# A change to a kernel

A Trainium2 kernel in raw Bass. Each change is traced through the code before it is run; then its result is given, and at the end why.

## The inputs

From the reference program:

~~~python
kernel_name = 'mk_gnn_resnorm_d1_gnn_r32_950bf6'
~~~

The reference program's inputs, by name, type and shape:

~~~text
x: float32 [50000, 128]
src: int32 [50000]
dst: int32 [50000]
edge_attr_3: float32 [50000, 3]
edge_weight: float32 [50000]
L0_gnn_W_up0: float32 [32, 32]
L0_gnn_W_up1: float32 [32, 32]
L0_gnn_mlp_w0: float32 [8, 64]
L0_gnn_mlp_b0: float32 [64]
L0_gnn_mlp_w1: float32 [64, 64]
L0_gnn_mlp_b1: float32 [64]
L0_gnn_mlp_w2: float32 [64, 128]
L0_gnn_mlp_b2: float32 [128]
L0_gnn_W_out0: float32 [64, 32]
L0_gnn_W_out1: float32 [64, 32]
~~~

## The kernel

This version passes the check below. Parts that the changes do not touch are left out, as marked.

~~~python
from contextlib import ExitStack
import concourse.bass as bass
from concourse import mybir
from concourse.alu_op_type import AluOpType as ALU
F32 = mybir.dt.float32
I32 = mybir.dt.int32
ACT = mybir.ActivationFunctionType
AX_X = mybir.AxisListType.X
P = 128
N = 50000
E = 50000
D = 128
MUL = 32
NB = 8
HID = 64
AVG = 16.0
EPS = 1e-5
G = 4
ROWE = G * P
UNITS = -(-E // ROWE)
FULL = E // ROWE
TILES = UNITS * G
PAIRS = UNITS // 2
LAG = 6
RING = 4
SRING = 8
STATS_AFTER = 4
NORM_AFTER = STATS_AFTER + 1
RATE = 3 / 4
FAR = 100.0
DENSE_FROM = 4
SPARE = (G + 1) * P
MIDW = 9 * MUL
ROWS = 14
PARTS = 127
CHUNK = PARTS * ROWS
CHUNKS = N // CHUNK
REST = N - CHUNKS * CHUNK
REST_ROWS = 2
REST_PARTS = REST // REST_ROWS
PIECE = 625
PIECES = N // PIECE
PIECES_FIRST = 2
ROUNDS = 3
SSTEPS = 5 + 3 * ROUNDS
RSQRT_BITS = float(0x5f3759df)
assert UNITS % 2 == 0 and LAG <= SRING and (UNITS - 2) % SRING == 0 and UNITS <= P and FULL == UNITS - 1 and FULL >= 96
assert NORM_AFTER > STATS_AFTER and NORM_AFTER > RING // 2 and (UNITS - 2) % RING == 0 and CHUNKS % 2 == 0 and PIECES % 2 == 0 and N % PIECE == 0 and REST == REST_ROWS * REST_PARTS and REST_PARTS <= P
def bass_gnn(nc, x, src, dst, edge_vec, edge_len, W_up0, W_up1, w0, b0, w1, b1, w2, b2, W_out0, W_out1, out):
    acc = nc.dram_tensor("acc", (N + SPARE, D), F32, kind="Internal").ap()
    ctx = ExitStack()
    with ctx:
        def sb(name, shape, dt=F32):
            return ctx.enter_context(nc.sbuf_tensor(name, shape, dt))
        def psum(name, shape):
            return ctx.enter_context(nc.psum_tensor(name, shape, F32))
        def sem(name):
            return ctx.enter_context(nc.semaphore(name))
        ident = sb("ident", [P, P])
        backward = sb("backward", [P, P])
        earlier = sb("earlier", [P, P])
        dump_row = sb("dump_row", [P, G], I32)
        dump_rowf = sb("dump_rowf", [P, G])
        zeros = sb("zeros", [P, SPARE // P, D])
        minus_k = sb("minus_k", [P, NB])
        up_raw = sb("up_raw", [P, D])
        up = sb("up", [P, D])
# ... lines 68 to 84 left out
        high_raw = sb("high_raw", [UNITS, G])
        low = sb("low", [1, UNITS, G])
        high = sb("high", [1, UNITS, G])
        meet = sb("meet", [1, UNITS, G * (G - 1) // 2])
        meet_too = sb("meet_too", [1, UNITS, G * (G - 1) // 2])
        piece_int = sb("piece_int", [1, UNITS], I32)
        pieces = sb("pieces", [1, UNITS])
        meet_unit = sb("meet_unit", [1, UNITS])
        by_index = sb("by_index", [1, PAIRS])
        scatter_orders = sb("scatter_orders", [1, UNITS], I32)
        least = [sb(f"least{k}", [1, 2 * P]) for k in range(2)]
        final_int = sb("final_int", [1, PAIRS], I32)
# ... lines 97 to 131 left out
        total = sb("total", [P, 4, ROWS, D])
        normed = sb("normed", [P, 2, ROWS, D])
        stats = sb("stats", [P, ROWS, 6])
        mean = sb("mean", [P, ROWS])
        half_gap = sb("half_gap", [P, ROWS])
        gap_sq = sb("gap_sq", [P, ROWS])
        var = sb("var", [P, ROWS])
        bits = sb("bits", [P, ROWS], I32)
        rstd = sb("rstd", [P, 2, ROWS])
        shift = sb("shift", [P, 2, ROWS])
# ... lines 142 to 160 left out
        spare_rows = sem("spare_rows")
# ... lines 162 to 169 left out
        weights = sem("weights")
        zeroed = sem("zeroed")
        index_in = sem("index_in")
        pool_passed = sem("pool_passed")
        sp_passed = sem("sp_passed")
        gathered = [sem(f"gathered{b}") for b in range(2)]
        basis_staged = sem("basis_staged")
        basisT_ps = sem("basisT_ps")
        senderT_ps = sem("senderT_ps")
# ... lines 179 to 197 left out
        sum_ready = [sem(f"sum_ready{r}") for r in range(2)]
        msg_ps = sem("msg_ps")
        msg_ready = sem("msg_ready")
        scattered = [[sem(f"scattered{b}_{i}") for i in range(G)] for b in range(2)]
        total_in = [sem(f"total_in{b}") for b in range(2)]
        stat_step = sem("stat_step")
        shift_ready = sem("shift_ready")
        stats_ready = sem("stats_ready")
        normed_ready = sem("normed_ready")
        stored = [sem(f"stored{b}") for b in range(2)]
        block = ctx.enter_context(nc.Block())
        WEIGHT_DMAS = 1 + 3 + G + 2 + 2 + 4 + 1 + 4
        def load_edges(engine, arrays):
            for to, v, w in arrays:
                flat = v if w == 1 else v.rearrange("e c -> (e c)")
                rows = to[:, :, :].rearrange("r q p -> r (q p)") if w == 1 else to[:, :, :, :].rearrange("r q p c -> r (q p c)")
                engine.dma_start(rows[0:96, :], flat[0:96 * ROWE * w].rearrange("(r e) -> r e", r=96)
                                 ).then_inc(edges_in, 16)
            engine.wait_ge(cleared, 4)
            for to, v, w in arrays:
                flat = v if w == 1 else v.rearrange("e c -> (e c)")
                rows = to[:, :, :].rearrange("r q p -> r (q p)") if w == 1 else to[:, :, :, :].rearrange("r q p c -> r (q p c)")
                for r0, r1 in ((96, FULL), (FULL, UNITS)):
                    n = (min(E, r1 * ROWE) - r0 * ROWE) * w
                    engine.dma_start(rows[r0:r1, 0:n // (r1 - r0)],
                                     flat[r0 * ROWE * w:r0 * ROWE * w + n].rearrange("(r e) -> r e", r=r1 - r0)
                                     ).then_inc(edges_in, 16)
        def column(v):
            return v.rearrange("(k a) -> k a", a=1)
        def wide(a, axis, n):
            a = a.unsqueeze(axis)
            shape = list(a.shape)
            shape[axis] = n
            return a.broadcast_to(shape)
        def turns(a, w):
            return a.rearrange("p (j w) (q r) -> p w q j r", w=2, r=2)[:, w]
        def row_tiles(a, w):
            return a[:, w:w + 3:2, 0:UNITS].rearrange("p q (j r) -> p q j r", r=2)
        @block.sync
        def _(sp):
            load_edges(sp, [(dst_raw, dst, 1), (vec_raw, edge_vec, 3)])
            sp.wait_ge(zeroed, 1)
            sp.dma_start(acc[N:N + SPARE, :].rearrange("(p k) d -> p k d", p=P), zeros[:, :, :]).then_inc(spare_rows, 16)
            def copy(h, b, waits=True):
                if waits:
                    sp.wait_ge(acc_init[b], 16 * h)
                    sp.sem_inc(sp_passed, 1)
                rows = bass.ds(N - PIECE - (2 * h + b) * PIECE, PIECE)
                to, of = (a[rows, :].rearrange("n d -> (n d)").rearrange("(p f) -> p f", p=P) for a in (acc, x))
                sp.dma_start(to, of).then_inc(acc_init[b], 16)
            for k in range(PIECES_FIRST):
                copy(k // 2, k % 2, waits=k >= 2)
            sp.wait_ge(consts, 1)
            sp.dma_start(up_raw[0:MUL, 0:MUL], W_up0).then_inc(loaded, 16)
            for c in range(3):
                rows = up_raw[MUL + c:MUL + c + 3 * (MUL - 1) + 1:3, MUL * (c + 1):MUL * (c + 2)]
                sp.dma_start(rows, W_up1).then_inc(loaded, 16)
            for i in range(G):
                sp.dma_start(mlp0_raw[NB * i:NB * (i + 1), i // 2, HID * (i % 2):HID * (i % 2 + 1)], w0
# ... lines 257 to 272 left out
            for b in range(2):
                sp.wait_ge(acc_init[b], 16 * (PIECES // 2))
            sp.wait_ge(tables, 1)
            def load(h, b):
                c = 2 * h + b
                sp.wait_ge(stats_ready, c + 1)
                sp.wait_ge(normed_ready, c + 1)
                sp.dma_start(total[0:PARTS, bass.ds(2 * (h % 2) + b, 1), :, :].rearrange("p b r d -> p (b r d)"),
                             acc[bass.ds(N - CHUNK - c * CHUNK, CHUNK), :].rearrange("(p r) d -> p (r d)", p=PARTS)
                             ).then_inc(total_in[b], 16)
            def landed(j):
                for i in range(G):
                    sp.wait_ge(scattered[1][i], 16 * j + 16)
            def store(h, b):
                c = 2 * h + b
                sp.wait_ge(normed_ready, c + 5)
                sp.sem_inc(sp_passed, 1)
                sp.dma_start(out[bass.ds(N - CHUNK - c * CHUNK, CHUNK), :].rearrange("(p r) d -> p (r d)", p=PARTS),
                             normed[0:PARTS, b, :, :].rearrange("p r d -> p (r d)")).then_inc(stored[b], 16)
            def orders_of(at):
                order = sp.value_load(dense_orders[0:1, bass.ds(at, 1)], min_val=0, max_val=2 * CHUNKS - 2)
                return [(order // 4, b, (order // 2 if b else order) % 2) for b in range(2)]
            def pair(j, stores=True):
                if stores:
                    for h, b, now in orders_of(j + 1):
                        with sp.If(now):
                            store(h, b)
                for h, b, now in orders_of(j + NORM_AFTER):
                    with sp.If(now):
                        landed(j)
                        load(h, b)
# ... lines 304 to 309 left out
            with sp.If(done % 2):
                load(half, 1)
            with sp.If(CHUNKS // 2 - (done + 1) // 2):
                with sp.Fori((done + 1) // 2, CHUNKS // 2) as h:
                    for b in range(2):
                        load(h, b)
            sp.wait_ge(stats_ready, CHUNKS + 1)
            sp.wait_ge(normed_ready, CHUNKS + 1)
            sp.dma_start(total[0:REST_PARTS, CHUNKS % 4, 0:REST_ROWS, :].rearrange("p r d -> p (r d)"),
                         acc[0:REST, :].rearrange("(p r) d -> p (r d)", p=REST_PARTS)).then_inc(total_in[0], 16)
            for b in range(2):
                sp.wait_ge(stored[b], 16 * (CHUNKS // 2 + 2 - b))
        @block.gpsimd
        def _(pool):
# ... lines 324 to 336 left out
            pool.iota(by_index[:, :], [[1, PAIRS]], base=0, channel_multiplier=0,
                      allow_small_or_imprecise_dtypes=True)
            pool.memset(final[:, :], 0.0)
            pool.memset(dense_orders[:, :], 0)
            for a in least:
                pool.memset(a[:, :], float(N))
            pool.memset(earlier[:, :], 1.0).then_inc(consts, 1)
            pool.wait_ge(consts, 2)
# ... lines 345 to 347 left out
                               base=1 - UNITS, pattern=[[1, P]], channel_multiplier=1).then_inc(consts, 1)
            pool.affine_select(out=earlier[:, :], in_=earlier[:, :], compare_op=ALU.is_gt, fill=0.0,
                               base=0, pattern=[[-1, P]], channel_multiplier=1).then_inc(consts, 1)
            def gathers(u):
                if u >= 2:
                    pool.wait_ge(gathered[u % 2], 16 * G * (u // 2))
                if u >= SRING:
                    pool.wait_ge(senderT_ps, u - SRING + 1)
                for i in range(G):
                    pool.indirect_dma_start(sender[:, u % SRING, i, :], None, x,
                                            bass.IndirectOffsetOnAxis(ap=index[:, u, 0, i:i + 1], axis=0)
                                            ).then_inc(gathered[u % 2], 16)
            def scatters(v):
                c = v % 2
                order = pool.value_load(scatter_orders[0:1, v:v + 1], min_val=2, max_val=2 * PIECES - 1)
                pool.wait_ge(acc_init[0], 16 * (order // 4) + 16)
                pool.wait_ge(acc_init[1], 16 * ((order + 2) // 4))
                meets = order % 2
                pool.wait_ge(rows_ready, v + 1)
                pool.wait_ge(msg_ready, v + 1)
                if v >= 1:
                    for i in range(G):
                        pool.wait_ge(scattered[1 - c][i], 16 * ((v + 1) // 2))
                for i in range(G):
                    if i >= 1:
                        if v >= 2:
                            pool.wait_ge(scattered[c][i - 1], 16 * (v // 2) + 16 * meets)
                        else:
                            pool.wait_ge(scattered[c][i - 1], 16)
                    pool.sem_inc(pool_passed, 1)
                    pool.indirect_dma_start(acc, bass.IndirectOffsetOnAxis(ap=index[:, v, 1, i:i + 1], axis=0),
                                            msg[:, v % RING, i, :], None, compute_op=ALU.add
                                            ).then_inc(scattered[c][i], 16)
            pool.wait_ge(index_in, 1)
            for u in range(LAG):
                gathers(u)
            pool.wait_ge(spare_rows, 16)
            pool.wait_ge(scatter_tables, 1)
            for v in range(UNITS):
                if v + LAG < UNITS:
                    gathers(v + LAG)
                scatters(v)
        @block.tensor
        def _(pe):
# ... lines 392 to 412 left out
            def turn(u, k):
# ... lines 414 to 420 left out
                for i in range(G):
                    mm = pe.transpose(ps_dst[:, i, :], dst_now[:, b, i:i + 1].broadcast_to([P, P]), ident[:, :])
                mm.then_inc(dst_ps, 1)
                pe.wait_ge(gathered[b], u * (16 * G // 2) + 16 * G - 16 * G * b // 2)
                if k >= 1:
                    pe.wait_ge(senderT_ready, u)
                for i in range(G):
                    mm = pe.transpose(ps_sT[:, P * i:P * (i + 1)], sender[:, k % SRING, i, :], ident[:, :])
                mm.then_inc(senderT_ps, 1)
            def hidden0(u, k):
                b = k % 2
                pe.wait_ge(basisT_ready, u + 1)
                for q in range(2):
                    mm = pe.matmul(ps_hid[:, q, :], mlp0[:, q, :], basisT[:, b, :], start=True, stop=True)
                mm.then_inc(hid0_ps, 1)
            def hidden1(u, k):
                pe.wait_ge(hid0_ready, u + 1)
                pe.matmul(ps_hid[:, 2:4, :], mlp1[:, :], hid0[:, k % 2, :], start=True, stop=True
                          ).then_inc(hid1_ps, 1)
            def project_up(u, k):
                b = k % 2
                pe.wait_ge(senderT_ready, u + 1)
                if k >= 1:
                    pe.wait_ge(up_used, u)
                for i in range(G):
                    mm = pe.matmul(ps_up[:, i, :], senderT[:, b, P * i:P * (i + 1)], up[:, :], start=True, stop=True)
                mm.then_inc(up_ps, 1)
            def radial(u, k):
                b = k % 2
                pe.wait_ge(hid1_ready, u + 1)
                for i in range(G):
                    mm = pe.matmul(ps_wts[:, i, :], hid1[:, b, P * (i // 2):P * (i // 2 + 1)], mlp2[:, i % 2, :],
                                   start=True, stop=True)
                mm.then_inc(wts_ps, 1)
            def sums(v, k, r):
                b = k % 2
                if r == 0:
                    pe.wait_ge(mid_ready, v + 1)
                if k >= 1:
                    pe.wait_ge(sum_ready[r], v)
                for i in range(2):
                    for h in range(2):
                        mm = pe.matmul(ps_sum[r][:, i, h, :], mid[:, b, 2 * r + i, P * h:P * (h + 1)],
                                       same[:, b, 2 * r + i, :], start=True, stop=True)
                mm.then_inc(sum_ps[r], 1)
            def project_out(v, k):
                b = k % 2
                if k >= 1:
                    pe.wait_ge(msg_ready, v)
                for i in range(G):
                    if i % 2 == 0:
                        pe.wait_ge(sum_ready[i // 2], v + 1)
                    for h in range(2):
                        mm = pe.matmul(ps_msg[:, i, 2 * MUL * h:2 * MUL * (h + 1)], sumT[:, b, i, h, :],
                                       outw[:, h, :], start=True, stop=True)
                mm.then_inc(msg_ps, 1)
            def unit(u, k, following=True, tail=False):
                if not tail:
                    hidden0(u, k)
# ... lines 480 to 499 left out
            unit(UNITS - 1, UNITS - 1, following=False)
            unit(UNITS, UNITS, tail=True)
        @block.scalar
        def _(act):
            load_edges(act, [(src_raw, src, 1), (len_raw, edge_len, 1)])
            for b in range(2):
                act.dma_start(start[:, b:b + 1], column(b0)).then_inc(stored[b], 16)
            len_units = len_all[:, :].rearrange("p (v i) -> p v i", i=G)
            vec_units = vec_all[:, :, :].rearrange("p (v i) c -> p v i c", i=G)
            for k, (a, to) in enumerate([(ps_len, len_units)] + [(ps_vec[c], vec_units[:, :, :, c]) for c in range(3)]):
                act.wait_ge(planes, 3 + k)
                for w in range(2):
                    mm = act.copy(turns(to, w), row_tiles(a, w))
                mm.then_inc(act_planes, 1)
            act.wait_ge(dve_pre, 3)
# ... lines 515 to 518 left out
            act.wait_ge(act_pre, 1)
            act.activation(basis_all[:, :, :], basis_all[:, :, :], ACT.Exp, scale=-0.5).then_inc(act_pre, 1)
            act.wait_ge(dve_pre, 5)
            act.activation(norm[:, :], norm[:, :], ACT.Sqrt).then_inc(act_pre, 1)
# ... lines 523 to 532 left out
            def stage(u, k):
                b = k % 2
                act.copy(basis[:, b, :].rearrange("p (i k) -> p i k", k=NB), basis_all[:, bass.ds(u * G, G), :])
                act.copy(dst_now[:, b, :], dst_all[:, bass.ds(u, 1), :].rearrange("p v i -> p (v i)")
                         ).then_inc(basis_staged, 1)
            def sums_out(v, k, r):
                b = k % 2
                act.wait_ge(sum_ps[r], v + 1)
                act.copy(sumT[:, b, 2 * r:2 * r + 2, :, :], ps_sum[r][:, :, :, :]).then_inc(sum_ready[r], 1)
            def msg_out(v, k):
                b = k % 2
                act.wait_ge(msg_ps, v + 1)
                slot = bass.ds(v % RING, 1)
                if k >= RING:
                    for i in range(G):
                        act.wait_ge(scattered[b][i], 8 * (v - b) - 8 * RING + 16)
                act.copy(msg[:, slot, :, 0:MUL].rearrange("p s i k -> p (s i) k"), ps_msg[:, :, 0:MUL])
                act.copy(msg[:, slot, :, MUL:D].rearrange("p s i (k c) -> p (s i) c k", c=3),
                         ps_msg[:, :, MUL:D].rearrange("p i (c k) -> p i c k", c=3)).then_inc(msg_ready, 1)
            def turned(u, k, stage_next=True):
                b = k % 2
                act.wait_ge(basisT_ps, u + 1)
                act.copy(basisT[:, b, :], ps_hid[0:G * NB, 2, :]).then_inc(basisT_ready, 1)
                act.wait_ge(senderT_ps, u + 1)
                act.copy(senderT[:, b, :], ps_sT[:, :]).then_inc(senderT_ready, 1)
                if stage_next:
                    stage(u + 2, k)
            def silu0(u, k):
                act.wait_ge(hid0_ps, u + 1)
                act.activation(hid0[:, k % 2, :], ps_hid[:, 0:2, :].rearrange("p q e -> p (q e)"), ACT.Silu,
                               bias=bias0[:, :]).then_inc(hid0_ready, 1)
            def unit(u, k, tail=False, meanwhile=None):
                b = k % 2
                if not tail:
# ... lines 567 to 569 left out
                if not tail:
                    act.wait_ge(hid1_ps, u + 1)
                    act.activation(hid1[:, b, :], ps_hid[:, 2:4, :].rearrange("p q e -> p (q e)"), ACT.Silu,
                                   bias=bias1[:, :]).then_inc(hid1_ready, 1)
                if k >= 1:
                    sums_out(u - 1, k - 1, 1)
# ... lines 576 to 582 left out
            act.wait_ge(act_pre, 2)
            act.sem_inc(stats_ready, 2)
            act.sem_inc(normed_ready, 4)
            def normalise(h, b, part, rows=ROWS, parts=PARTS, store=False):
                c = 2 * h + b
                if part == 0:
                    act.wait_ge(shift_ready, c + 1)
                    act.wait_ge(stored[b], 16 * h + 16)
                quarter = bass.ds(2 * (h % 2) + b, 1)
                half = (rows + 1) // 2
                for r in (range(half, rows) if part else range(half)):
                    mm = act.activation(normed[0:parts, b, r, :],
                                        total[0:parts, quarter, r, :].rearrange("p b d -> p (b d)"), ACT.Identity,
                                        scale=rstd[0:parts, b, r:r + 1], bias=shift[0:parts, b, r:r + 1])
                if part == 0:
                    return
                mm.then_inc(normed_ready, 1)
                if not store:
                    return
                act.wait_ge(normed_ready, c + 5)
                to = out[bass.ds(N - CHUNK - c * CHUNK, CHUNK) if rows == ROWS else slice(0, REST), :]
                act.dma_start(to.rearrange("(p r) d -> p (r d)", p=parts),
                              normed[0:parts, b, 0:rows, :].rearrange("p r d -> p (r d)")).then_inc(stored[b], 16)
            def pair(j, k):
                order = act.value_load(dense_orders[0:1, bass.ds(j, 1)], min_val=0, max_val=2 * CHUNKS - 2)
                for part in range(2):
                    def dense():
                        for b in range(2):
                            with act.If((order // 2 if b else order) % 2):
                                normalise(order // 4, b, part)
                    unit(2 * j + part, k + part, meanwhile=dense)
# ... lines 614 to 627 left out
            with act.If(done % 2):
                for part in range(2):
                    normalise(half, 1, part, store=True)
            with act.If(CHUNKS // 2 - (done + 1) // 2):
                with act.Fori((done + 1) // 2, CHUNKS // 2) as h:
                    for b in range(2):
                        for part in range(2):
                            normalise(h, b, part, store=True)
            for part in range(2):
                normalise(CHUNKS // 2, 0, part, REST_ROWS, REST_PARTS, store=True)
        @block.vector
        def _(dve):
            dve.memset(zeros[:, :, :], 0.0).then_inc(zeroed, 1)
            dve.wait_ge(edges_in, 16 * 12)
            dve.tensor_copy(src_rawf[:, :, :], src_raw[:, :, :])
            dve.tensor_copy(dst_rawf[:, :, :], dst_raw[:, :, :]).then_inc(edges_f32, 1)
            dve.wait_ge(edges_f32, 1)
            dve.tensor_reduce(low_raw[:, :], dst_rawf[:, :, :], AX_X, ALU.min).then_inc(tile_ends, 1)
            dve.tensor_reduce(high_raw[:, :], dst_rawf[:, :, :], AX_X, ALU.max).then_inc(tile_ends, 1)
            dve.wait_ge(planes, 1)
            for w in range(2):
# ... lines 649 to 666 left out
            dve.wait_ge(act_planes, 4)
            dve.tensor_scalar(len_clip[:, :], len_all[:, :], 0.0, 1.0, ALU.max, ALU.min).then_inc(dve_pre, 1)
            dve.tensor_scalar(beyond[:, :], len_all[:, :], 1.0, FAR, ALU.is_gt, ALU.mult).then_inc(dve_pre, 1)
            dve.wait_ge(dve_pre, 2)
            dve.tensor_tensor(len_clip[:, :], len_clip[:, :], beyond[:, :], ALU.add).then_inc(dve_pre, 1)
            dve.tensor_tensor(vec_sq[:, :, :], vec_all[:, :, :], vec_all[:, :, :], ALU.mult).then_inc(dve_pre, 1)
            dve.wait_ge(dve_pre, 4)
            dve.tensor_reduce(norm[:, :], vec_sq[:, :, :], AX_X, ALU.add).then_inc(dve_pre, 1)
            def directions():
                dve.wait_ge(act_pre, 3)
                dve.tensor_scalar(norm[:, :], norm[:, :], 1e-12, None, ALU.add).then_inc(dve_pre, 1)
                dve.wait_ge(dve_pre, 6)
                dve.reciprocal(norm[:, :], norm[:, :]).then_inc(dve_pre, 1)
                dve.wait_ge(dve_pre, 7)
                dve.tensor_tensor(vec_all[:, :, :], vec_all[:, :, :], wide(norm[:, :], 2, 3), ALU.mult
                                  ).then_inc(directions_ready, 1)
                dve.wait_ge(directions_ready, 1)
            steps = [0]
            def link(ins):
                steps[0] += 1
                ins.then_inc(table_step, 1)
                dve.wait_ge(table_step, steps[0])
            def make_scatter_orders():
                at = 0
                for apart in range(1, G):
                    n = G - apart
                    dve.tensor_tensor(meet[:, :, at:at + n], high[:, :, 0:n], low[:, :, apart:G], ALU.is_ge)
                    mm = dve.tensor_tensor(meet_too[:, :, at:at + n], high[:, :, apart:G], low[:, :, 0:n], ALU.is_ge)
                    at += n
                link(mm)
                link(dve.tensor_tensor(meet[:, :, :], meet[:, :, :], meet_too[:, :, :], ALU.mult))
                link(dve.tensor_reduce(meet_unit[:, :], meet[:, :, :], AX_X, ALU.max))
                link(dve.tensor_reduce(pieces[:, :], high[:, :, :], AX_X, ALU.max))
                link(dve.tensor_scalar(piece_int[:, :], pieces[:, :], -(PIECE - 1) / 2, 1.0 / PIECE, ALU.add, ALU.mult))
                link(dve.tensor_copy(pieces[:, :], piece_int[:, :]))
                link(dve.tensor_scalar(pieces[:, :], pieces[:, :], 1.0, float(PIECES - 1), ALU.max, ALU.min))
                dve.scalar_tensor_tensor(out=scatter_orders[:, :], in0=pieces[:, :], scalar=2.0, in1=meet_unit[:, :],
                                         op0=ALU.mult, op1=ALU.add).then_inc(scatter_tables, 1)
            def make_dense_orders():
                link(dve.tensor_reduce(least[0][:, 0:UNITS], low[:, :, :], AX_X, ALU.min))
# ... lines 707 to 710 left out
                while reach < UNITS:
                    link(dve.tensor_tensor(least[1 - now][:, 0:UNITS], least[now][:, 0:UNITS],
                                           least[now][:, reach:UNITS + reach], ALU.min))
                    now, reach = 1 - now, 2 * reach
                by_pair = least[now][:, 0:UNITS].rearrange("p (j b) -> p j b", b=2)[:, :, 1]
                link(dve.tensor_scalar(final_int[:, :], by_pair, -(CHUNK - 1) / 2, 1.0 / CHUNK, ALU.add, ALU.mult))
                link(dve.tensor_copy(rising[:, :], final_int[:, :]))
                link(dve.tensor_scalar(rising[:, :], rising[:, :], float(CHUNKS), None, ALU.min))
                link(dve.memset(rising[:, 0:DENSE_FROM], 0.0))
                link(dve.scalar_tensor_tensor(out=least[0][:, P:P + PAIRS], in0=by_index[:, :], scalar=-RATE,
                                              in1=rising[:, :], op0=ALU.mult, op1=ALU.add))
                now, reach = 0, 1
                while reach < PAIRS:
# ... lines 724 to 743 left out
                dve.scalar_tensor_tensor(out=dense_orders[:, NORM_AFTER:NORM_AFTER + PAIRS], in0=half_chunk[:, :],
                                         scalar=4.0, in1=fresh[:, :], op0=ALU.mult, op1=ALU.add).then_inc(tables, 1)
                dve.wait_ge(tables, 1)
            make_scatter_orders()
            dve.wait_ge(loaded, 16 * WEIGHT_DMAS)
            def equal_receivers(u, k):
                b = k % 2
                dst_col = dst_all[:, bass.ds(u, 1), :].rearrange("p v i -> p (v i)")
                dve.wait_ge(dst_ps, u + 1)
                if k >= 2:
                    dve.wait_ge(sum_ps[1], u - 1)
                dve.tensor_tensor(same[:, b, :, :], ps_dst[:, :, :], wide(dst_col, 2, P), ALU.is_equal
                                  ).then_inc(same_ready, 1)
                dve.wait_ge(same_ready, u + 1)
                for i in range(G):
                    mm = dve.tensor_tensor_reduce(junk[:, b, i, :], same[:, b, i, :], earlier[:, :], 1.0, 0.0,
                                                  ALU.mult, ALU.add, count[:, b, i:i + 1])
                mm.then_inc(counted, 1)
            def receiver_rows(u, k, step):
# ... lines 763 to 768 left out
                else:
                    dve.wait_ge(rowf_ready, u + 1)
                    dve.tensor_tensor(index[:, bass.ds(u, 1), 1, :].rearrange("p s i -> p (s i)"),
                                      rowf[:, b, :], dst_all[:, bass.ds(u, 1), :].rearrange("p v i -> p (v i)"),
                                      ALU.add).then_inc(rows_ready, 1)
            def products(u, k):
                b = k % 2
                y = vec_all[:, bass.ds(u * G, G), :]
                w, md = wts[:, b, :, :], mid[:, b, :, :]
                s, v = ps_up[:, :, 0:MUL], ps_up[:, :, MUL:D].rearrange("p i (c k) -> p i c k", c=3)
                pairs = md[:, :, 0:8 * MUL].rearrange("p i (c k) -> p i c k", c=4)
                pj = proj[:, b, :, :].rearrange("p i (c k) -> p i c k", c=3)
                dve.wait_ge(up_ps, u + 1)
                dve.tensor_tensor(pj, v, wide(y, 3, MUL), ALU.mult).then_inc(dve_step, 1)
                receiver_rows(u, k, 0)
                dve.wait_ge(dve_step, 2 * u + 1)
                dve.tensor_reduce(dot[:, b, :, :], pj.rearrange("p i c k -> p i k c"), AX_X, ALU.add
                                  ).then_inc(dve_step_dot, 1)
                receiver_rows(u, k, 1)
                dve.wait_ge(wts_ps, u + 1)
                dve.tensor_tensor(w, ps_wts[:, :, :], wide(bias2[:, :], 1, G), ALU.add).then_inc(wts_ready, 1)
                dve.wait_ge(wts_ready, u + 1)
                dve.tensor_tensor(md[:, :, 8 * MUL:9 * MUL], w[:, :, MUL:2 * MUL], s, ALU.mult
                                  ).then_inc(dve_step, 1)
                dve.tensor_tensor(md[:, :, 0:MUL], w[:, :, 0:MUL], s, ALU.mult)
                dve.tensor_tensor(pairs[:, :, 1:4, MUL:2 * MUL], v, wide(w[:, :, 2 * MUL:3 * MUL], 2, 3), ALU.mult
                                  ).then_inc(up_used, 1)
                dve.wait_ge(dve_step, 2 * u + 2)
                dve.tensor_tensor(pairs[:, :, 1:4, 0:MUL], wide(md[:, :, 8 * MUL:9 * MUL], 2, 3), wide(y, 3, MUL),
                                  ALU.mult)
                dve.wait_ge(dve_step_dot, u + 1)
                dve.tensor_tensor(md[:, :, MUL:2 * MUL], w[:, :, 3 * MUL:D], dot[:, b, :, :], ALU.mult
                                  ).then_inc(mid_ready, 1)
            def unit(u, k, following=True):
                products(u, k)
                if following:
                    equal_receivers(u + 1, k + 1)
            def moments(h, b, rows=ROWS, parts=PARTS):
                c = 2 * h + b
                quarter = bass.ds(2 * (h % 2) + b, 1)
                dve.wait_ge(total_in[b], 16 * h + 16)
                for r in range(rows):
                    mm = dve.bn_stats(stats[0:parts, r, :], total[0:parts, quarter, r, :].rearrange("p b d -> p (b d)"))
                mm.then_inc(stats_ready, 1)
            def statistics(h, b, rows=ROWS, parts=PARTS):
                c = 2 * h + b
                st = stats[0:parts, 0:rows, :]
                mn, hg, gs = (a[0:parts, 0:rows] for a in (mean, half_gap, gap_sq))
                vr, rs, sh, bt = (a for a in (var[0:parts, 0:rows], rstd[0:parts, b, 0:rows],
                                              shift[0:parts, b, 0:rows], bits[0:parts, 0:rows]))
                step = SSTEPS * c
                dve.wait_ge(stats_ready, c + 3)
                dve.tensor_tensor(mn, st[:, :, 1], st[:, :, 4], ALU.add)
                dve.tensor_tensor(vr, st[:, :, 2], st[:, :, 5], ALU.add)
                dve.tensor_tensor(hg, st[:, :, 1], st[:, :, 4], ALU.subtract).then_inc(stat_step, 1)
                dve.wait_ge(stat_step, step + 1)
                dve.scalar_tensor_tensor(out=gs, in0=hg, scalar=0.25, in1=hg, op0=ALU.mult, op1=ALU.mult)
                dve.tensor_scalar(vr, vr, 1.0 / D, EPS, ALU.mult, ALU.add).then_inc(stat_step, 1)
                dve.wait_ge(stat_step, step + 2)
                dve.tensor_tensor(vr, vr, gs, ALU.add).then_inc(stat_step, 1)
                dve.wait_ge(stat_step, step + 3)
                dve.tensor_scalar(bt, vr.bitcast(I32), 1, None, ALU.logical_shift_right).then_inc(stat_step, 1)
                dve.wait_ge(stat_step, step + 4)
                dve.wait_ge(normed_ready, c + 3)
                dve.tensor_scalar(rs.bitcast(I32), bt, -1.0, RSQRT_BITS, ALU.mult, ALU.add).then_inc(stat_step, 1)
                for k in range(ROUNDS):
                    dve.wait_ge(stat_step, step + 5 + 3 * k)
                    dve.tensor_tensor(gs, rs, rs, ALU.mult).then_inc(stat_step, 1)
                    dve.wait_ge(stat_step, step + 6 + 3 * k)
                    dve.scalar_tensor_tensor(out=gs, in0=gs, scalar=-0.5, in1=vr, op0=ALU.mult, op1=ALU.mult
                                             ).then_inc(stat_step, 1)
                    dve.wait_ge(stat_step, step + 7 + 3 * k)
                    dve.scalar_tensor_tensor(out=rs, in0=gs, scalar=1.5, in1=rs, op0=ALU.add, op1=ALU.mult
                                             ).then_inc(stat_step, 1)
                dve.wait_ge(stat_step, step + SSTEPS)
                dve.scalar_tensor_tensor(out=sh, in0=mn, scalar=-0.5, in1=rs, op0=ALU.mult, op1=ALU.mult
                                         ).then_inc(shift_ready, 1)
            def pair(j, k, last=False):
                order = dve.value_load(dense_orders[0:1, bass.ds(j + NORM_AFTER - STATS_AFTER, 1)], min_val=0,
                                       max_val=2 * CHUNKS - 2)
                for part in range(2):
                    unit(2 * j + part, k + part, following=part == 0 or not last)
                    for b in range(2):
                        with dve.If((order // 2 if b else order) % 2):
                            (statistics if part else moments)(order // 4, b)
# ... lines 854 to 863 left out
            with dve.If(done % 2):
                moments(half, 1)
                statistics(half, 1)
            with dve.If(CHUNKS // 2 - (done + 1) // 2):
                with dve.Fori((done + 1) // 2, CHUNKS // 2) as h:
                    for b in range(2):
                        moments(h, b)
                        statistics(h, b)
            moments(CHUNKS // 2, 0, REST_ROWS, REST_PARTS)
            statistics(CHUNKS // 2, 0, REST_ROWS, REST_PARTS)
_INS = ['x', 'src', 'dst', 'edge_attr_3', 'edge_weight', 'L0_gnn_W_up0', 'L0_gnn_W_up1', 'L0_gnn_mlp_w0',
        'L0_gnn_mlp_b0', 'L0_gnn_mlp_w1', 'L0_gnn_mlp_b1', 'L0_gnn_mlp_w2', 'L0_gnn_mlp_b2', 'L0_gnn_W_out0',
        'L0_gnn_W_out1']
def kernel(**inputs):
# ... lines 878 to 883 left out
    for name in _INS:
        a = _np.ascontiguousarray(inputs[name])
        arrays[f"in_{name}_dram"] = a
        args.append(nc.dram_tensor(f"in_{name}_dram", a.shape, _mybir.dt.from_np(a.dtype), kind="ExternalInput").ap())
    args.append(nc.dram_tensor("out_0_dram", (N, D), F32, kind="ExternalOutput").ap())
# ... lines 889 to 892 left out
~~~

## The check

Each version is built for the chip and then run in the instruction-level simulator with its race detector on. The run must end, and the outputs must be finite and agree with the reference within bounds. A version can fail by a data race, a semaphore race, a deadlock, NaN or inf, wrong values, a read of memory that it has not written, or a refusal by the build. The simulator fills memory that was never written with NaN and refuses most reads of bytes that still belong to an earlier tile. The race detector takes semaphore waits and drains, with what follows from them, as order. Queue order serves between TensorE's matmuls and transposes, except in the row-tile case below; on another engine it does not order a compute instruction's write after an earlier compute instruction's read, whatever the distance. It also counts as data races, when nothing orders them, two engines on one PSUM bank and 32-partition quadrant, reads included; two matmuls from different row tiles of one tiling mode into one bank and quadrant; and two Pool instructions in which different Q7 cores both read or both write the same 16 partitions, the cores being counted from each operand's start partition. A wait on an engine's compute instruction covers its earlier compute instructions. Most reads of SBUF or PSUM bytes last written under another tensor's name are refused, padding included.

## Change 1, to the kernel above

~~~diff
--- before.py
+++ after.py
@@ -31,13 +31,12 @@
 DENSE_FROM = 4
 SPARE = (G + 1) * P
 MIDW = 9 * MUL
-ROWS = 14
-PARTS = 127
-CHUNK = PARTS * ROWS
-CHUNKS = N // CHUNK
-REST = N - CHUNKS * CHUNK
+ROWS = 13
+CHUNK = P * ROWS
+STEP = CHUNK - 6
+CHUNKS = 30
 REST_ROWS = 2
-REST_PARTS = REST // REST_ROWS
+REST = P * REST_ROWS
 PIECE = 625
 PIECES = N // PIECE
 PIECES_FIRST = 2
@@ -45,7 +44,7 @@
 SSTEPS = 5 + 3 * ROUNDS
 RSQRT_BITS = float(0x5f3759df)
 assert UNITS % 2 == 0 and LAG <= SRING and (UNITS - 2) % SRING == 0 and UNITS <= P and FULL == UNITS - 1 and FULL >= 96
-assert NORM_AFTER > STATS_AFTER and NORM_AFTER > RING // 2 and (UNITS - 2) % RING == 0 and CHUNKS % 2 == 0 and PIECES % 2 == 0 and N % PIECE == 0 and REST == REST_ROWS * REST_PARTS and REST_PARTS <= P
+assert NORM_AFTER > STATS_AFTER and NORM_AFTER > RING // 2 and (UNITS - 2) % RING == 0 and CHUNKS % 2 == 0 and PIECES % 2 == 0 and N % PIECE == 0 and N - CHUNK - (CHUNKS - 1) * STEP in range(REST + 1)
 def bass_gnn(nc, x, src, dst, edge_vec, edge_len, W_up0, W_up1, w0, b0, w1, b1, w2, b2, W_out0, W_out1, out):
     acc = nc.dram_tensor("acc", (N + SPARE, D), F32, kind="Internal").ap()
     ctx = ExitStack()
@@ -85,8 +84,8 @@
         high_raw = sb("high_raw", [UNITS, G])
         low = sb("low", [1, UNITS, G])
         high = sb("high", [1, UNITS, G])
-        meet = sb("meet", [1, UNITS, G * (G - 1) // 2])
-        meet_too = sb("meet_too", [1, UNITS, G * (G - 1) // 2])
+        meet = sb("meet", [1, 2, TILES])
+        meet_too = sb("meet_too", [1, 2, TILES])
         piece_int = sb("piece_int", [1, UNITS], I32)
         pieces = sb("pieces", [1, UNITS])
         meet_unit = sb("meet_unit", [1, UNITS])
@@ -172,7 +171,7 @@
         index_in = sem("index_in")
         pool_passed = sem("pool_passed")
         sp_passed = sem("sp_passed")
-        gathered = [sem(f"gathered{b}") for b in range(2)]
+        gathered = [[sem(f"gathered{b}_{i}") for i in range(G)] for b in range(2)]
         basis_staged = sem("basis_staged")
         basisT_ps = sem("basisT_ps")
         senderT_ps = sem("senderT_ps")
@@ -198,7 +197,7 @@
         sum_ready = [sem(f"sum_ready{r}") for r in range(2)]
         msg_ps = sem("msg_ps")
         msg_ready = sem("msg_ready")
-        scattered = [[sem(f"scattered{b}_{i}") for i in range(G)] for b in range(2)]
+        slot_done = [[sem(f"slot_done{b}_{i}") for i in range(G)] for b in range(2)]
         total_in = [sem(f"total_in{b}") for b in range(2)]
         stat_step = sem("stat_step")
         shift_ready = sem("shift_ready")
@@ -230,7 +229,7 @@
             shape[axis] = n
             return a.broadcast_to(shape)
         def turns(a, w):
-            return a.rearrange("p (j w) (q r) -> p w q j r", w=2, r=2)[:, w]
+            return a.rearrange("p (j w) (r q) -> p w q j r", w=2, r=2)[:, w]
         def row_tiles(a, w):
             return a[:, w:w + 3:2, 0:UNITS].rearrange("p q (j r) -> p q j r", r=2)
         @block.sync
@@ -277,18 +276,19 @@
                 c = 2 * h + b
                 sp.wait_ge(stats_ready, c + 1)
                 sp.wait_ge(normed_ready, c + 1)
-                sp.dma_start(total[0:PARTS, bass.ds(2 * (h % 2) + b, 1), :, :].rearrange("p b r d -> p (b r d)"),
-                             acc[bass.ds(N - CHUNK - c * CHUNK, CHUNK), :].rearrange("(p r) d -> p (r d)", p=PARTS)
+                sp.dma_start(total[:, bass.ds(2 * (h % 2) + b, 1), :, :].rearrange("p b r d -> p (b r d)"),
+                             acc[bass.ds(N - CHUNK - c * STEP, CHUNK), :].rearrange("(p r) d -> p (r d)", p=P)
                              ).then_inc(total_in[b], 16)
             def landed(j):
                 for i in range(G):
-                    sp.wait_ge(scattered[1][i], 16 * j + 16)
+                    sp.wait_ge(slot_done[1][i], 16 * j + 32)
             def store(h, b):
                 c = 2 * h + b
                 sp.wait_ge(normed_ready, c + 5)
+                sp.wait_ge(stored[1 - b], 16 * h + 16 + 16 * b)
                 sp.sem_inc(sp_passed, 1)
-                sp.dma_start(out[bass.ds(N - CHUNK - c * CHUNK, CHUNK), :].rearrange("(p r) d -> p (r d)", p=PARTS),
-                             normed[0:PARTS, b, :, :].rearrange("p r d -> p (r d)")).then_inc(stored[b], 16)
+                sp.dma_start(out[bass.ds(N - CHUNK - c * STEP, CHUNK), :].rearrange("(p r) d -> p (r d)", p=P),
+                             normed[:, b, :, :].rearrange("p r d -> p (r d)")).then_inc(stored[b], 16)
             def orders_of(at):
                 order = sp.value_load(dense_orders[0:1, bass.ds(at, 1)], min_val=0, max_val=2 * CHUNKS - 2)
                 return [(order // 4, b, (order // 2 if b else order) % 2) for b in range(2)]
@@ -315,8 +315,8 @@
                         load(h, b)
             sp.wait_ge(stats_ready, CHUNKS + 1)
             sp.wait_ge(normed_ready, CHUNKS + 1)
-            sp.dma_start(total[0:REST_PARTS, CHUNKS % 4, 0:REST_ROWS, :].rearrange("p r d -> p (r d)"),
-                         acc[0:REST, :].rearrange("(p r) d -> p (r d)", p=REST_PARTS)).then_inc(total_in[0], 16)
+            sp.dma_start(total[:, CHUNKS % 4, 0:REST_ROWS, :].rearrange("p r d -> p (r d)"),
+                         acc[0:REST, :].rearrange("(p r) d -> p (r d)", p=P)).then_inc(total_in[0], 16)
             for b in range(2):
                 sp.wait_ge(stored[b], 16 * (CHUNKS // 2 + 2 - b))
         @block.gpsimd
@@ -338,6 +338,7 @@
                       allow_small_or_imprecise_dtypes=True)
             pool.memset(final[:, :], 0.0)
             pool.memset(dense_orders[:, :], 0)
+            pool.memset(meet[:, :, :], 0.0)
             for a in least:
                 pool.memset(a[:, :], float(N))
             pool.memset(earlier[:, :], 1.0).then_inc(consts, 1)
@@ -348,36 +349,38 @@
                                base=1 - UNITS, pattern=[[1, P]], channel_multiplier=1).then_inc(consts, 1)
             pool.affine_select(out=earlier[:, :], in_=earlier[:, :], compare_op=ALU.is_gt, fill=0.0,
                                base=0, pattern=[[-1, P]], channel_multiplier=1).then_inc(consts, 1)
+            def landed(n):
+                return slot_done[n // G % 2][n % G], 16 * (n // G // 2) + 32
+            def here(u, i):
+                return (slot_done[u][i], 16) if u < 2 else (gathered[u % 2][i], 16 * (u // 2))
             def gathers(u):
-                if u >= 2:
-                    pool.wait_ge(gathered[u % 2], 16 * G * (u // 2))
                 if u >= SRING:
                     pool.wait_ge(senderT_ps, u - SRING + 1)
                 for i in range(G):
+                    if u >= 1:
+                        pool.wait_ge(*here(u - 1, i))
                     pool.indirect_dma_start(sender[:, u % SRING, i, :], None, x,
                                             bass.IndirectOffsetOnAxis(ap=index[:, u, 0, i:i + 1], axis=0)
-                                            ).then_inc(gathered[u % 2], 16)
+                                            ).then_inc(here(u, i)[0], 16)
             def scatters(v):
-                c = v % 2
                 order = pool.value_load(scatter_orders[0:1, v:v + 1], min_val=2, max_val=2 * PIECES - 1)
                 pool.wait_ge(acc_init[0], 16 * (order // 4) + 16)
                 pool.wait_ge(acc_init[1], 16 * ((order + 2) // 4))
                 meets = order % 2
                 pool.wait_ge(rows_ready, v + 1)
                 pool.wait_ge(msg_ready, v + 1)
-                if v >= 1:
-                    for i in range(G):
-                        pool.wait_ge(scattered[1 - c][i], 16 * ((v + 1) // 2))
                 for i in range(G):
-                    if i >= 1:
-                        if v >= 2:
-                            pool.wait_ge(scattered[c][i - 1], 16 * (v // 2) + 16 * meets)
-                        else:
-                            pool.wait_ge(scattered[c][i - 1], 16)
+                    n = G * v + i
+                    if n >= 3:
+                        pool.wait_ge(*landed(n - 3))
+                    for of in (n - 2, n - 1) if i == 0 else (n - 1,):
+                        if of >= 0:
+                            to, count_after = landed(of)
+                            pool.wait_ge(to, count_after - 16 + 16 * meets)
                     pool.sem_inc(pool_passed, 1)
                     pool.indirect_dma_start(acc, bass.IndirectOffsetOnAxis(ap=index[:, v, 1, i:i + 1], axis=0),
                                             msg[:, v % RING, i, :], None, compute_op=ALU.add
-                                            ).then_inc(scattered[c][i], 16)
+                                            ).then_inc(slot_done[v % 2][i], 16)
             pool.wait_ge(index_in, 1)
             for u in range(LAG):
                 gathers(u)
@@ -421,10 +424,13 @@
                 for i in range(G):
                     mm = pe.transpose(ps_dst[:, i, :], dst_now[:, b, i:i + 1].broadcast_to([P, P]), ident[:, :])
                 mm.then_inc(dst_ps, 1)
-                pe.wait_ge(gathered[b], u * (16 * G // 2) + 16 * G - 16 * G * b // 2)
                 if k >= 1:
                     pe.wait_ge(senderT_ready, u)
                 for i in range(G):
+                    if k < 2:
+                        pe.wait_ge(slot_done[b][i], 16)
+                    else:
+                        pe.wait_ge(gathered[b][i], 8 * (u - b))
                     mm = pe.transpose(ps_sT[:, P * i:P * (i + 1)], sender[:, k % SRING, i, :], ident[:, :])
                 mm.then_inc(senderT_ps, 1)
             def hidden0(u, k):
@@ -545,7 +551,7 @@
                 slot = bass.ds(v % RING, 1)
                 if k >= RING:
                     for i in range(G):
-                        act.wait_ge(scattered[b][i], 8 * (v - b) - 8 * RING + 16)
+                        act.wait_ge(slot_done[b][i], 8 * (v - b) - 8 * RING + 32)
                 act.copy(msg[:, slot, :, 0:MUL].rearrange("p s i k -> p (s i) k"), ps_msg[:, :, 0:MUL])
                 act.copy(msg[:, slot, :, MUL:D].rearrange("p s i (k c) -> p (s i) c k", c=3),
                          ps_msg[:, :, MUL:D].rearrange("p i (c k) -> p i c k", c=3)).then_inc(msg_ready, 1)
@@ -583,7 +589,7 @@
             act.wait_ge(act_pre, 2)
             act.sem_inc(stats_ready, 2)
             act.sem_inc(normed_ready, 4)
-            def normalise(h, b, part, rows=ROWS, parts=PARTS, store=False):
+            def normalise(h, b, part, rows=ROWS, store=False):
                 c = 2 * h + b
                 if part == 0:
                     act.wait_ge(shift_ready, c + 1)
@@ -591,18 +597,19 @@
                 quarter = bass.ds(2 * (h % 2) + b, 1)
                 half = (rows + 1) // 2
                 for r in (range(half, rows) if part else range(half)):
-                    mm = act.activation(normed[0:parts, b, r, :],
-                                        total[0:parts, quarter, r, :].rearrange("p b d -> p (b d)"), ACT.Identity,
-                                        scale=rstd[0:parts, b, r:r + 1], bias=shift[0:parts, b, r:r + 1])
+                    mm = act.activation(normed[:, b, r, :],
+                                        total[:, quarter, r, :].rearrange("p b d -> p (b d)"), ACT.Identity,
+                                        scale=rstd[:, b, r:r + 1], bias=shift[:, b, r:r + 1])
                 if part == 0:
                     return
                 mm.then_inc(normed_ready, 1)
                 if not store:
                     return
                 act.wait_ge(normed_ready, c + 5)
-                to = out[bass.ds(N - CHUNK - c * CHUNK, CHUNK) if rows == ROWS else slice(0, REST), :]
-                act.dma_start(to.rearrange("(p r) d -> p (r d)", p=parts),
-                              normed[0:parts, b, 0:rows, :].rearrange("p r d -> p (r d)")).then_inc(stored[b], 16)
+                act.wait_ge(stored[1 - b], 16 * h + 16 + 16 * b)
+                to = out[bass.ds(N - CHUNK - c * STEP, CHUNK) if rows == ROWS else slice(0, REST), :]
+                act.dma_start(to.rearrange("(p r) d -> p (r d)", p=P),
+                              normed[:, b, 0:rows, :].rearrange("p r d -> p (r d)")).then_inc(stored[b], 16)
             def pair(j, k):
                 order = act.value_load(dense_orders[0:1, bass.ds(j, 1)], min_val=0, max_val=2 * CHUNKS - 2)
                 for part in range(2):
@@ -634,7 +641,7 @@
                         for part in range(2):
                             normalise(h, b, part, store=True)
             for part in range(2):
-                normalise(CHUNKS // 2, 0, part, REST_ROWS, REST_PARTS, store=True)
+                normalise(CHUNKS // 2, 0, part, REST_ROWS, store=True)
         @block.vector
         def _(dve):
             dve.memset(zeros[:, :, :], 0.0).then_inc(zeroed, 1)
@@ -687,15 +694,18 @@
                 ins.then_inc(table_step, 1)
                 dve.wait_ge(table_step, steps[0])
             def make_scatter_orders():
-                at = 0
-                for apart in range(1, G):
-                    n = G - apart
-                    dve.tensor_tensor(meet[:, :, at:at + n], high[:, :, 0:n], low[:, :, apart:G], ALU.is_ge)
-                    mm = dve.tensor_tensor(meet_too[:, :, at:at + n], high[:, :, apart:G], low[:, :, 0:n], ALU.is_ge)
-                    at += n
+                lo, hi = (a[:, :, :].rearrange("p v i -> p (v i)") for a in (low, high))
+                for apart in range(1, 3):
+                    n = TILES - apart
+                    dve.tensor_tensor(meet[:, apart - 1, apart:TILES], hi[:, 0:n], lo[:, apart:TILES], ALU.is_ge)
+                    mm = dve.tensor_tensor(meet_too[:, apart - 1, apart:TILES], hi[:, apart:TILES], lo[:, 0:n], ALU.is_ge)
                 link(mm)
-                link(dve.tensor_tensor(meet[:, :, :], meet[:, :, :], meet_too[:, :, :], ALU.mult))
-                link(dve.tensor_reduce(meet_unit[:, :], meet[:, :, :], AX_X, ALU.max))
+                for apart in range(1, 3):
+                    mm = dve.tensor_tensor(meet[:, apart - 1, apart:TILES], meet[:, apart - 1, apart:TILES],
+                                           meet_too[:, apart - 1, apart:TILES], ALU.mult)
+                link(mm)
+                link(dve.tensor_tensor(meet[:, 0, :], meet[:, 0, :], meet[:, 1, :], ALU.max))
+                link(dve.tensor_reduce(meet_unit[:, :], meet[:, 0, :].rearrange("p (v i) -> p v i", i=G), AX_X, ALU.max))
                 link(dve.tensor_reduce(pieces[:, :], high[:, :, :], AX_X, ALU.max))
                 link(dve.tensor_scalar(piece_int[:, :], pieces[:, :], -(PIECE - 1) / 2, 1.0 / PIECE, ALU.add, ALU.mult))
                 link(dve.tensor_copy(pieces[:, :], piece_int[:, :]))
@@ -713,7 +723,7 @@
                                            least[now][:, reach:UNITS + reach], ALU.min))
                     now, reach = 1 - now, 2 * reach
                 by_pair = least[now][:, 0:UNITS].rearrange("p (j b) -> p j b", b=2)[:, :, 1]
-                link(dve.tensor_scalar(final_int[:, :], by_pair, -(CHUNK - 1) / 2, 1.0 / CHUNK, ALU.add, ALU.mult))
+                link(dve.tensor_scalar(final_int[:, :], by_pair, -(STEP - 1) / 2 - (CHUNK - STEP), 1.0 / STEP, ALU.add, ALU.mult))
                 link(dve.tensor_copy(rising[:, :], final_int[:, :]))
                 link(dve.tensor_scalar(rising[:, :], rising[:, :], float(CHUNKS), None, ALU.min))
                 link(dve.memset(rising[:, 0:DENSE_FROM], 0.0))
@@ -803,19 +813,18 @@
                 products(u, k)
                 if following:
                     equal_receivers(u + 1, k + 1)
-            def moments(h, b, rows=ROWS, parts=PARTS):
+            def moments(h, b, rows=ROWS):
                 c = 2 * h + b
                 quarter = bass.ds(2 * (h % 2) + b, 1)
                 dve.wait_ge(total_in[b], 16 * h + 16)
                 for r in range(rows):
-                    mm = dve.bn_stats(stats[0:parts, r, :], total[0:parts, quarter, r, :].rearrange("p b d -> p (b d)"))
+                    mm = dve.bn_stats(stats[:, r, :], total[:, quarter, r, :].rearrange("p b d -> p (b d)"))
                 mm.then_inc(stats_ready, 1)
-            def statistics(h, b, rows=ROWS, parts=PARTS):
+            def statistics(h, b, rows=ROWS):
                 c = 2 * h + b
-                st = stats[0:parts, 0:rows, :]
-                mn, hg, gs = (a[0:parts, 0:rows] for a in (mean, half_gap, gap_sq))
-                vr, rs, sh, bt = (a for a in (var[0:parts, 0:rows], rstd[0:parts, b, 0:rows],
-                                              shift[0:parts, b, 0:rows], bits[0:parts, 0:rows]))
+                st = stats[:, 0:rows, :]
+                mn, hg, gs, vr, bt = (a[:, 0:rows] for a in (mean, half_gap, gap_sq, var, bits))
+                rs, sh = (a[:, b, 0:rows] for a in (rstd, shift))
                 step = SSTEPS * c
                 dve.wait_ge(stats_ready, c + 3)
                 dve.tensor_tensor(mn, st[:, :, 1], st[:, :, 4], ALU.add)
@@ -869,8 +878,8 @@
                     for b in range(2):
                         moments(h, b)
                         statistics(h, b)
-            moments(CHUNKS // 2, 0, REST_ROWS, REST_PARTS)
-            statistics(CHUNKS // 2, 0, REST_ROWS, REST_PARTS)
+            moments(CHUNKS // 2, 0, REST_ROWS)
+            statistics(CHUNKS // 2, 0, REST_ROWS)
 _INS = ['x', 'src', 'dst', 'edge_attr_3', 'edge_weight', 'L0_gnn_W_up0', 'L0_gnn_W_up1', 'L0_gnn_mlp_w0',
         'L0_gnn_mlp_b0', 'L0_gnn_mlp_w1', 'L0_gnn_mlp_b1', 'L0_gnn_mlp_w2', 'L0_gnn_mlp_b2', 'L0_gnn_W_out0',
         'L0_gnn_W_out1']
~~~

### Trace

1. Hunks in order.
 - Constants: `ROWS` 13, `CHUNK` = 1664, `STEP` = 1658, `CHUNKS` 30, `REST` 256; `PARTS` and `REST_PARTS` go; the assert changes.
 - `meet`, `meet_too` become `[1, 2, TILES]`.
 - `gathered` becomes one semaphore per parity and tile; `scattered` becomes `slot_done`.
 - `turns`: `(q r)` becomes `(r q)`, so tile order inside a unit changes.
 - SP `load`, `landed`, `store`, rest load: 128 partitions, new row starts, a new `stored[1 - b]` wait.
 - Pool: memset of `meet`; helpers `landed`, `here`; new waits in `gathers` and `scatters`.
 - PE `turn`: a wait per tile.
 - ACT: `msg_out` count; `normalise` on 128 partitions, with the new store wait.
 - DVE: meet table over neighbouring tiles; `by_pair` rounding; `moments` and `statistics` on 128 partitions.

2. Sizes. UNITS = 98, TILES = 392. 50000 - 1664 - 29*1658 = 254, inside `range(REST + 1)`. Chunk 29 starts at row 254 and the rest covers 0..255, so every row is covered. `total` shrinks by 4*128*4 = 2048 B and `normed` by 1024 B per partition; the two meet tensors grow by 784 B each. Space falls.

3. Do overlapping stores to `out` race? Neighbouring chunks share 6 rows. `stored[b]` starts at 16 from the `start` loads and stands at 16h+32 after chunk (h, b). For b=0 the predecessor is (h-1, 1): count 16h+16, the value waited for. For b=1 it is (h, 0): 16h+32, also matched. At h=0, b=0 the wait is `stored[1]` >= 16, met by the bias load. The rest, h=15, waits `stored[1]` >= 256 = 16+15*16. ACT's tail uses the same formula, so the change of issuer is covered. Each `stored[b]` has one DMA in flight, since `normalise` part 0 waits for 16h+16 first. The final SP wait, b=0: 16*17, matches 1+16 increments; b=1: 16*16, matches 1+15. Ordered.

4. Rest slot: `CHUNKS % 4` = 2, and `quarter` for h=15, b=0 is 2*(1)+0 = 2. `stats_ready` and `normed_ready` >= 31 equal c+1 for c=30. They match.

5. Chunk readiness. In the coordinate that runs down from the top row, chunk c needs c*1658+1664 <= M, giving floor((M-6)/1658) chunks. The code rounds (M - 828.5 - 6)/1658; with remainder 0 to 1657 the fraction runs from -0.4997 to 0.4997, so rounding is the floor, and fp32 error near 30 is far below the 0.0003 margin. What of M < 6? It rounds to -1, where the old formula gave 0 for nonnegative M. `rising[:, 0:DENSE_FROM]` is zeroed, so early pairs are covered; for later pairs M < 6 needs receivers far out of order, or thousands of them in the top six rows. Lines of `make_dense_orders` that could clamp it are left out, and no printed line shows such input. This remains a small doubt. `max_val` 58 = 4*14+2 fits one chunk per pair, as RATE 3/4 implies.

6. Gathers. `here(u, i)` is `slot_done[u][i]`, 16 for u<2; u=2 gives `gathered[0][i]`, 16; u=97 gives `gathered[1][i]`, 768. Gather (u, i) waits for (u-1, i), which itself waited for (u-2, i), so each semaphore has one gather in flight. PE's `8 * (u - b)` is 16 at u=2 and u=3, 768 at u=97. The `sender` slot still waits on `senderT_ps`. PE's k in its loop is in left-out lines; k at least 2 beyond the first two turns is needed for this branch, and `turn` already distinguishes k by the same convention.

7. Can a scatter satisfy PE's `slot_done[b][i]` >= 16 for k<2? Scatter v waits `msg_ready` v+1, which follows PE's transposes of unit v through senderT, up and mid. PE has passed the wait by then. Pool has also seen each first gather land: `gathers(1)` waits on unit 0, `gathers(2)` on unit 1, both before any scatter. No semaphore race.

8. Scatters. `landed(n)` is `slot_done[n // 4 % 2][n % 4]`, 16*(n//8)+32. For n=0: 32 = gather 16 + scatter 16. For n=391: 16*48+32 = 800 = 16+49*16. Tile n always waits for n-3; n-4 and older landed through earlier issues. So n, n-1, n-2 may be in flight, with different i, hence different `dump_row` columns. With `meets` 1, i=0 waits for n-2 and n-1, and each later tile for n-1, so n-2 was waited for one tile earlier. With `meets` 0 the count is 16 lower, already reached by the previous use of that semaphore; at n=1 that is 16, met by the gather.

9. Does the removed all-of-previous-unit wait leave a cross-unit conflict? Tile 4v against 4v-1 and 4v-2 is what the new meet table tests: `hi[n-apart] >= lo[n]` and the reverse, apart 1 and 2, in flat tile order. Farther tiles have landed. Correctness needs `low`/`high` laid out in the same i order as `index`. Their writing lines are left out; `turns` is shared and changed at its definition, so arrays going through it stay consistent.

10. SP's `landed(j)` waits `slot_done[1][i]` >= 16j+32, exactly unit 2j+1. Unit 2j: tile 8j+7 was issued after waits for 8j+4, and 8j+6 waited for 8j+3, so all of unit 2j is covered. ACT's `msg_out`: 8(v-b)-32+32 for v=4 is 32, unit 0's scatter; for v=97 it is 768 = unit 93's 16*46+32. Right slot release.

11. Meet table initialisation. Before the max, `meet[0, 0]` and `meet[1, 0:2]` are written only by the Pool memset, which precedes `memset(earlier...).then_inc(consts, 1)`. DVE gets `low` and `high` through PE transposes needing `backward`, after consts; the PE waits are left out. `meet_too` is read only from `apart` on, all written. Both multiplications write separate rows, and `link(mm)` covers the earlier one. The max reads fully written rows; the reduce sees `[1, 98, 4]`. All operands are SBUF on partition 0, legal for VectorE.

12. `turns`: the result is still `p q j r`; only strides of q and r swap, matching `row_tiles` in shape. Membership of a unit is unchanged; dst, len and vec move together.

13. Deadlock? `gathers` waits only on earlier gathers and PE; `scatters` on earlier scatters, `msg_ready` and `acc_init`; ACT on unit v-4's scatters. SP's new store wait is on a store it issued earlier. No cycle appears.

14. Weighing: no fault follows from printed lines. The riskiest new access is an accumulating scatter of unit v while tiles of unit v-1 are in flight, closed by `pool.wait_ge(*landed(n - 3))` together with the `meets` wait on n-2 and n-1; the Trainium skill's DMA page warns that overlapping accumulates in flight lose additions, and these waits keep them apart. Residual doubt lies in the left-out order of `low`/`high` and the -1 of step 5. The forecast is a pass.

Verdict before the run: it passes the check (chance of passing: 85 in 100).

### Result

The version passed the check.

## Why change 1 passed

A near version failed with a semaphore race:

~~~text
SemaphoreRace: Pool (I-589) waits for semaphore $125 gathered0 >= 16, which can be met by Pool (I-577) (incremented it to 16) and also by Pool (I-586) (incremented it to 64): on hardware the wait may pass after either.
~~~

From that version to this one (the hunks that bear on the fault; 10 others are left out):

~~~diff
--- before.py
+++ after.py
@@ -172,5 +172,5 @@
         pool_passed = sem("pool_passed")
         sp_passed = sem("sp_passed")
-        gathered = [sem(f"gathered{b}") for b in range(2)]
+        gathered = [[sem(f"gathered{b}_{i}") for i in range(G)] for b in range(2)]
         basis_staged = sem("basis_staged")
         basisT_ps = sem("basisT_ps")
@@ -350,5 +351,7 @@
                                base=0, pattern=[[-1, P]], channel_multiplier=1).then_inc(consts, 1)
             def landed(n):
-                return scattered[n // G % 2][n % G], 16 * (n // G // 2) + 32
+                return slot_done[n // G % 2][n % G], 16 * (n // G // 2) + 32
+            def here(u, i):
+                return (slot_done[u][i], 16) if u < 2 else (gathered[u % 2][i], 16 * (u // 2))
             def gathers(u):
                 if u >= SRING:
@@ -356,8 +359,8 @@
                 for i in range(G):
                     if u >= 1:
-                        pool.wait_ge(gathered[(u - 1) % 2], 16 * G * ((u - 1) // 2) + 16 * (i + 1))
+                        pool.wait_ge(*here(u - 1, i))
                     pool.indirect_dma_start(sender[:, u % SRING, i, :], None, x,
                                             bass.IndirectOffsetOnAxis(ap=index[:, u, 0, i:i + 1], axis=0)
-                                            ).then_inc(gathered[u % 2], 16)
+                                            ).then_inc(here(u, i)[0], 16)
             def scatters(v):
                 order = pool.value_load(scatter_orders[0:1, v:v + 1], min_val=2, max_val=2 * PIECES - 1)
@@ -425,8 +425,11 @@
                     mm = pe.transpose(ps_dst[:, i, :], dst_now[:, b, i:i + 1].broadcast_to([P, P]), ident[:, :])
                 mm.then_inc(dst_ps, 1)
-                pe.wait_ge(gathered[b], u * (16 * G // 2) + 16 * G - 16 * G * b // 2)
                 if k >= 1:
                     pe.wait_ge(senderT_ready, u)
                 for i in range(G):
+                    if k < 2:
+                        pe.wait_ge(slot_done[b][i], 16)
+                    else:
+                        pe.wait_ge(gathered[b][i], 8 * (u - b))
                     mm = pe.transpose(ps_sT[:, P * i:P * (i + 1)], sender[:, k % SRING, i, :], ident[:, :])
                 mm.then_inc(senderT_ps, 1)
~~~

The change most easily breaks where Pool's gathers overlap. `gathers(u)` no longer waits for all of unit u-2; each gather waits only for its own tile i of unit u-1, so up to four gathers are in flight. The near version counted them all on one semaphore per parity, `gathered[u % 2]`, and waited for `16 * G * ((u - 1) // 2) + 16 * (i + 1)`. With several DMAs adding to one count, 16 does not say which gather landed: the message says the wait for `gathered0 >= 16` "can be met by Pool (I-577) ... and also by Pool (I-586)". The skill's DMA page warns of the same fault where DMAs in flight share a semaphore, and advises one semaphore per in-flight slot.

This version gives each parity and tile its own semaphore through `here(u, i)`. Gather (u, i) waits for (u-1, i), which waited for (u-2, i), so the previous user of a semaphore has landed before it is incremented again. The first two units use `slot_done[u][i]`, whose first 16 is thus the gather's, and the first scatter takes it from there to 32. PE waits per tile: `slot_done[b][i]` at 16, then `8 * (u - b)`. A scatter adds to `slot_done` only after `msg_ready`, hence after PE's early waits.

On a chip. No chip run of this version is shown, and a pass in the simulator leaves that open.

The trace in hindsight. Steps 6 and 7 decided it: one gather in flight per semaphore, and scatters unable to meet the early waits.

Step 8 holds in its landing counts, 32 for n=0 and 800 for n=391, and in which tiles may be in flight; only "hence different `dump_row` columns" is a guess, since the use of `dump_row` lies in left-out lines.

Step 13 leaves `rows_ready` out of the waits of `scatters`, and SP's first new store wait, at h=0 and b=0, is on ACT's bias load (step 3), not on "a store it issued earlier"; neither stopped the run.

Steps 5, 6, 9 and 11 lean on left-out lines: the rest of `make_dense_orders`, PE's loop index, and the writing of `low` and `high`. The pass settles these for the tested inputs; whether those hold receivers far out of order, which would give the -1 of step 5, is not shown.

To carry over. When a change lets several DMAs be in flight at once, check for each wait that every increment it does not count is ordered after the wait or after the increments it counts; where a semaphore is shared by two uses, check this for the second use's increments against the first use's waits.
